# A change to a kernel

A Trainium2 kernel in raw Bass. Each change is traced through the code before it is run; then its result is given, and at the end why.

## The inputs

From the reference program:

~~~python
kernel_name = 'mk_seq_preln_d1_jaxref_r8_b5619e'
_drawn_inputs = setup_inputs
def setup_inputs(seed: int=0):
    np.random.seed(seed)
    _w = jnp.asarray
    def _L0_attn_setup():
        import jax, jax.numpy as jnp
        import numpy as np
        NUM_HEADS = 16
        key = jax.random.key(seed)
        ks = jax.random.split(key, 9)
        B, S, D = (2, 256, 256)
        scale = 1.0 / np.sqrt(D).astype(np.float32)
        x = jax.random.normal(ks[0], (B, S, D), jnp.float32)
        wq = jax.random.normal(ks[1], (D, D), jnp.float32) * scale
        wk = jax.random.normal(ks[2], (D, D), jnp.float32) * scale
        wv = jax.random.normal(ks[3], (D, D), jnp.float32) * scale
        wo = jax.random.normal(ks[4], (D, D), jnp.float32) * scale
        bq = jax.random.normal(ks[5], (D,), jnp.float32) * 0.02
        bk = jax.random.normal(ks[6], (D,), jnp.float32) * 0.02
        bv = jax.random.normal(ks[7], (D,), jnp.float32) * 0.02
        bo = jax.random.normal(ks[8], (D,), jnp.float32) * 0.02
        return {'x': x, 'wq': wq, 'bq': bq, 'wk': wk, 'bk': bk, 'wv': wv, 'bv': bv, 'wo': wo, 'bo': bo}
    _L0_attn_in = _L0_attn_setup()
    def _L0_ffn_setup():
        import jax, jax.numpy as jnp
        import numpy as np
        NUM_EXPERTS = 64
        TOP_K = 8
        HIDDEN = 256
        INTER = 128
        key = jax.random.key(seed)
        k1, k2, k3, k4 = jax.random.split(key, 4)
        scale = 1.0 / np.sqrt(HIDDEN)
        hidden_states = jax.random.normal(k1, (4, 256, HIDDEN), dtype=jnp.float32)
        gate_w = jax.random.normal(k2, (NUM_EXPERTS, HIDDEN), dtype=jnp.float32) * scale
        w13 = jax.random.normal(k3, (NUM_EXPERTS, 2 * INTER, HIDDEN), dtype=jnp.float32) * scale
        w2 = jax.random.normal(k4, (NUM_EXPERTS, HIDDEN, INTER), dtype=jnp.float32) * (1.0 / np.sqrt(INTER))
        return {'hidden_states': hidden_states, 'gate_w': gate_w, 'w13': w13, 'w2': w2}
    _L0_ffn_in = _L0_ffn_setup()
    _d = {'L0_attn_x': _L0_attn_in['x'], 'L0_attn_wq': _L0_attn_in['wq'], 'L0_attn_bq': _L0_attn_in['bq'], 'L0_attn_wk': _L0_attn_in['wk'], 'L0_attn_bk': _L0_attn_in['bk'], 'L0_attn_wv': _L0_attn_in['wv'], 'L0_attn_bv': _L0_attn_in['bv'], 'L0_attn_wo': _L0_attn_in['wo'], 'L0_attn_bo': _L0_attn_in['bo'], 'L0_ffn_gate_w': _L0_ffn_in['gate_w'], 'L0_ffn_w13': _L0_ffn_in['w13'], 'L0_ffn_w2': _L0_ffn_in['w2']}
    _x0 = _d['L0_attn_x']
    _d['L0_attn_x'] = jax.random.normal(jax.random.fold_in(jax.random.key(seed), 1), (8, 256, 256), dtype=_x0.dtype)
    del _x0
    return _d
def setup_inputs(seed=0):
    import zlib
    import numpy as np
    out = dict(_drawn_inputs(seed))
    spreads = {}
    factors = {'L0_attn_bq': 8.0, 'L0_attn_bk': 8.0, 'L0_attn_bv': 2.694, 'L0_attn_bo': 2.777}
    for name, (base, spread) in spreads.items():
        noise = np.random.default_rng([zlib.crc32(name.encode()), seed]).standard_normal(out[name].shape)
        drawn = base * np.exp(spread * noise) if base else spread * noise
        out[name] = jnp.asarray(drawn.astype(out[name].dtype))
    for name, factor in factors.items():
        out[name] = (out[name] * factor).astype(out[name].dtype)
    return out
~~~

## The kernel

This version passes the check below. Parts that the changes do not touch are left out, as marked.

~~~python
import numpy as np
import concourse.bass as bass
from concourse import mybir
from contextlib import ExitStack
NB, SEQ, D = 8, 256, 256
NH, HD = 16, 16
NE, TOPK, INTER = 64, 8, 128
P = 128
T = NB * SEQ
NT = T // P
QT = SEQ // P
DC = D // P
PAIRS = NH // 2
VW = HD + 1
CAPT = 3
PT = 108
CAP = CAPT * PT
REG = T + P
IDC, PRC = D, D + 1
RW = D + 1 + NE
DUMMY = CAP
WW = DC * 2 * INTER + D
EPS = 1e-5
SCALE = float(HD) ** -0.5
LOW = -1e30
RSQRT_MAGIC = 0x5F3759DF
LN_CUT = 6
LN_LINKS = LN_CUT + 2 * 3
OVT = -((CAP - T) // P)
MAX_OVER = 115
LOOP_B = (2, 6)
C_ID, C_LT, C_CAUSAL, C_BASE, C_EVEN, C_ODD, C_EIDX, C_IOTA, C_THR, C_END = (
    np.cumsum([0, P, P, P, NE, 1, 1, NE, 1, OVT]).tolist())
def program(nc, x, wq, wk, wv, wo, bqk, bv, bo, gate, experts, consts, ids, y):
    fp32, bf16, i32 = mybir.dt.float32, mybir.dt.bfloat16, mybir.dt.int32
    fp32r = mybir.dt.float32r
    ALU, ACT, AX = mybir.AluOpType, mybir.ActivationFunctionType, mybir.AxisListType
    routed = nc.dram_tensor("routed", [NE * REG, RW], fp32, kind="Internal").ap()
    acc = [nc.dram_tensor(f"acc{i}", [T + DUMMY, D], fp32, kind="Internal").ap() for i in range(2)]
    over_table = nc.dram_tensor("over_table", [P, 4], i32, kind="Internal").ap()
    ctx = ExitStack()
    with ctx:
        def sb(name, shape, dt=fp32):
            return ctx.enter_context(nc.sbuf_tensor(name, shape, dt))
        def sem(name):
            return ctx.enter_context(nc.semaphore(name))
        bank = [ctx.enter_context(nc.psum_tensor(f"bank{i}", [P, 512], fp32)) for i in range(8)]
        ps_s1, ps_s0, ps_t1, ps_t0, ps_o0, ps_o1, ps_x0, ps_x1 = bank
        ps_tx, ps_g, ps_u, ps_oa, ps_ob = (bank[0], bank[1]), bank[2], bank[3], (bank[4], bank[6]), (bank[5], bank[7])
        cst = sb("cst", [P, C_END])
        idt = sb("idt", [P, CAPT + NT], i32)
        ident = cst[:, C_ID:C_ID + P]
        ident_b = sb("ident_b", [P, P], bf16)
# ... lines 54 to 63 left out
        bos = sb("bos", [P, D])
        pad_rows = sb("pad_rows", [P, CAPT, RW])
        xall = sb("xall", [P, NT, D])
        xn = sb("xn", [P, QT, D])
# ... lines 68 to 88 left out
        rest = sb("rest", [P, QT, NE])
        chosen = sb("chosen", [P, QT, NE], bf16)
        seen = sb("seen", [P, NE], bf16)
        nmx = sb("nmx", [P, QT])
        elg = sb("elg", [P, QT, NE])
        esum = sb("esum", [P, QT])
        erec = sb("erec", [P, QT])
        place = sb("place", [P, QT, NE])
        slotf = sb("slotf", [P, QT, TOPK])
        slots = sb("slots", [P, NT, TOPK], i32)
        cnt = sb("cnt", [P, NE])
        gt = sb("gt", [P, NE, OVT])
        nov = sb("nov", [P, NE])
        onese = sb("onese", [P, NE])
        cum = sb("cum", [P, NE])
        ge = sb("ge", [P, NE])
        eq = sb("eq", [P, NE])
        ovv = sb("ovv", [P, 8])
        ovi = sb("ovi", [P, 4], i32)
        wexp = [sb(f"wexp{i}", [P, WW]) for i in range(4)]
        xt = [sb(f"xt{i}", [P, CAPT, RW]) for i in range(4)]
        xT = sb("xT", [P, DC, P])
        whi, wlo = ([sb(f"w{n}{i}", [P, WW], fp32r) for i in range(4)] for n in ("hi", "lo"))
        xhi, xlo = ([sb(f"x{n}{i}", [P, DC, CAP], fp32r) for i in range(2)] for n in ("hi", "lo"))
        hhi, hlo = ([sb(f"h{n}{i}", [P, CAP], fp32r) for i in range(2)] for n in ("hi", "lo"))
        sg = [sb(f"sg{i}", [P, CAP]) for i in range(2)]
        hT = [sb(f"hT{i}", [P, CAP]) for i in range(2)]
        osb = [sb(f"osb{i}", [P, CAPT, D]) for i in range(2)]
        tok = [sb(f"tok{i}", [P, CAPT], i32) for i in range(4)]
        wgt = [sb(f"wgt{i}", [P, CAPT]) for i in range(4)]
        s_x0, s_xrest, s_w, s_cst = sem("x_first"), sem("x_rest"), sem("weights_in"), sem("consts_in")
        pad_link, s_held = sem("pad_link"), sem("wait_held")
        s_prep, s_padrow, s_bkm = sem("consts_ready"), sem("pad_row_ready"), sem("key_bias_ready")
        xn_ready, xnT_ps, xnT_ready = sem("xn_ready"), sem("xnT_ps"), sem("xnT_ready")
        q_ps, k_ps, v_ps = sem("q_ps"), sem("k_ps"), sem("v_ps")
        q_ready, k_ready, v_ready = sem("q_ready"), sem("k_ready"), sem("v_ready")
        s1_done, s0_done = sem("s1_done"), sem("s0_done")
        nm1_ready, nm0_ready = sem("nm1_ready"), sem("nm0_ready")
        p1_ready, p0_ready = sem("p1_ready"), sem("p0_ready")
        t1_done, t0_done = sem("t1_done"), sem("t0_done")
        pt1_ready, pt0_ready, av_done = sem("pt1_ready"), sem("pt0_ready"), sem("av_done")
        norm_link, attn_ready, aT_ps, aT_ready = sem("norm_link"), sem("attn_ready"), sem("aT_ps"), sem("aT_ready")
        wo_ps, x2_ready, xb_ready = sem("wo_ps"), sem("x2_ready"), sem("xb_ready")
        bvw_ready, bias_ps, bias_ready = sem("bvw_ready"), sem("bias_ps"), sem("bias_ready")
        ln_link, st_done = sem("ln_link"), [sem("st1_done"), sem("st2_done")]
        xn2_ready, x2T_ps, x2T_ready = sem("xn2_ready"), sem("x2T_ps"), sem("x2T_ready")
        lg_ps, lg_read, top_link, mask_ready = sem("lg_ps"), sem("lg_read"), sem("top_link"), sem("mask_ready")
        e_ready, pr_link, probs_ready, rowx_ready = sem("e_ready"), sem("pr_link"), sem("probs_ready"), sem("rowx_ready")
        rank_ps, rank_read, sl_link, slots_ready = sem("rank_ps"), sem("rank_read"), sem("sl_link"), sem("slots_ready")
        prefill_done, acc_init = sem("prefill_done"), sem("acc_init")
        scattered = [sem(f"scattered{k}") for k in range(TOPK)]
        cnt_ps, ov_link, ov_ready, ov_stored = sem("cnt_ps"), sem("ov_link"), sem("ov_ready"), sem("ov_stored")
        w_in = [sem(f"w_in{i}") for i in range(4)]
        xt_in = [sem(f"xt_in{i}") for i in range(4)]
        tx_ps = [sem("tx0_ps"), sem("tx1_ps")]
        xh_ready, xl_ready = ([sem(f"x{n}{c}_ready") for c in range(DC)] for n in "hl")
        wh_ready, wl_ready, hh_ready, hl_ready = sem("wh_ready"), sem("wl_ready"), sem("hh_ready"), sem("hl_ready")
        g_ps, u_ps, sg_ready, h_ready = sem("g_ps"), sem("u_ps"), sem("sg_ready"), sem("h_ready")
        oa_ps, ob_ps, oa_out, ob_out = sem("oa_ps"), sem("ob_ps"), sem("oa_out"), sem("ob_out")
        added, tw_ready = [sem("added0"), sem("added1")], sem("tw_ready")
        v_pad, v_ld, v_tx, v_xT, v_gu, v_sg, v_h = (sem("v_" + n) for n in ("pad", "ld", "tx", "xT", "gu", "sg", "h"))
        v_o, v_osb, v_add = sem("v_o"), sem("v_osb"), sem("v_add")
        f_in, f_sum, f_out = [sem(f"f_in{i}") for i in range(4)], sem("f_sum"), sem("f_out")
        block = ctx.enter_context(nc.Block())
        def wait(eng, s, value):
            if not isinstance(value, int) or value > 0:
                eng.wait_ge(s, value)
        def carry_wait(eng):
            eng.sem_inc(s_held, 1)
        def batches(eng, step):
            lo, hi = LOOP_B
            for b in range(lo):
                step(b, b % 2, b)
            with eng.Fori(0, (hi - lo) // 2) as i:
                step(i * 2 + lo, 0, lo)
                step(i * 2 + lo + 1, 1, lo)
            for b in range(hi, NB + 2):
                step(b, b % 2, b)
        def expert_loop(eng, step):
            for k in range(4):
                step(0, k, k)
            with eng.Fori(1, NE // 4 - 1) as q:
                for k in range(4):
                    step(q, k, 4 + k)
            for e in range(NE - 4, NE + 1):
                step(e // 4, e % 4, e)
        def before(q, k):
            return (q, k - 1) if k else (q - 1, 3)
        def after(q, k):
            return (q, k + 1) if k < 3 else (q + 1, 0)
        def earlier_adds(q, k):
            return (q * 2 + k // 2) * (16 * CAPT)
        def unit(b, s):
            return b * PAIRS + s
        @block.sync
        def _(sp):
# ... lines 185 to 193 left out
            sp.wait_ge(s_padrow, 1)
            with sp.Fori(0, NE) as e:
                sp.dma_start(routed[bass.ds(e * REG, CAP), :].rearrange("(t p) d -> p t d", p=PT),
                             pad_rows[0:PT, :, :]).then_inc(prefill_done, 16)
            for t in range(0, NT, 2):
                sp.dma_start(acc[1][t * P:(t + 2) * P, :].rearrange("(t p) d -> p t d", p=P),
                             pad_rows[:, 0:2, 0:D]).then_inc(acc_init, 16)
            for a in acc:
                sp.dma_start(a[T:T + DUMMY, :].rearrange("(t p) d -> p t d", p=PT),
                             pad_rows[0:PT, :, 0:D]).then_inc(acc_init, 16)
            for e in range(4):
                sp.dma_start(wexp[e][:, :], experts[e]).then_inc(w_in[e], 16)
            with sp.Fori(0, NB) as b:
                at = sp.snap(b * SEQ)
                tile = sp.snap(b * QT)
                sp.wait_ge(x2_ready, b + 1)
                sp.dma_start(acc[0][bass.ds(at, SEQ), :].rearrange("(t p) d -> p t d", p=P),
                             xb[:, bass.ds(tile, QT), :]).then_inc(acc_init, 16)
            sp.wait_ge(ov_ready, 1)
            sp.dma_start(over_table, ovi[:, :]).then_inc(ov_stored, 16)
            for e in range(4):
                sp.wait_ge(scattered[TOPK - 1 - e], 16 * NT)
                sp.dma_start(xt[e][0:PT, :, :], routed[e * REG:e * REG + CAP, :].rearrange("(t p) d -> p t d", p=PT))\
                    .then_inc(xt_in[e], 16)
            for k in range(TOPK - 4):
                sp.wait_ge(scattered[k], 16 * NT)
            with sp.Fori(1, NE // 4) as q:
                for k in range(4):
                    row, wrow = sp.snap((q * 4 + k) * REG), sp.snap((q * 4 + k) * P)
                    used = sp.snap(q * 4 + (k - 3))
                    sp.wait_ge(tw_ready, used)
                    sp.dma_start(xt[k][0:PT, :, :], routed[bass.ds(row, CAP), :].rearrange("(t p) d -> p t d", p=PT))\
                        .then_inc(xt_in[k], 16)
                    sp.wait_ge(wl_ready, used)
                    sp.dma_start(wexp[k][:, :], experts.rearrange("e p w -> (e p) w")[bass.ds(wrow, P), :])\
                        .then_inc(w_in[k], 16)
            sp.wait_ge(ov_stored, 16)
            total = sp.value_load(over_table[0:1, 3:4], min_val=0, max_val=MAX_OVER)
            sp.wait_ge(tw_ready, NE - 3)
            sp.wait_ge(wl_ready, NE - 3)
            with sp.If(total > 0):
                with sp.Fori(0, total) as t:
                    row = sp.value_load(over_table[bass.ds(t, 1), 0:1], min_val=0, max_val=NE * REG - P)
                    e = sp.value_load(over_table[bass.ds(t, 1), 1:2], min_val=0, max_val=NE - 1)
                    pad = sp.value_load(over_table[bass.ds(t, 1), 2:3], min_val=0, max_val=NE * REG - P)
                    sp.dma_start(routed[bass.ds(pad, P), :], pad_rows[:, 0, :]).then_inc(v_pad, 16)
                    sp.dma_start(wexp[0][:, :], experts[bass.ds(e, 1)].rearrange("e p w -> (e p) w")).then_inc(v_ld, 16)
                    src, padded = routed[bass.ds(row, P), :], sp.snap(t * 16 + 16)
                    sp.wait_ge(v_pad, padded)
                    sp.dma_start(xt[0][:, 0, :], src).then_inc(v_ld, 16)
                    sp.wait_ge(v_add, t * 16 + 16)
                    carry_wait(sp)
            sp.wait_ge(added[0], 16 * CAPT * NE // 2)
            n, r = NT // 4, T // 4
            for a in range(2):
                if a == 1:
                    sp.wait_ge(added[1], 16 * CAPT * NE // 2)
                for c in range(4):
                    sp.dma_start((xb, rows)[a][:, n * c:n * c + n, 0:D],
                                 acc[a][r * c:r * c + r, :].rearrange("(t p) d -> p t d", p=P)).then_inc(f_in[c], 16)
            for c in range(4):
                sp.wait_ge(f_sum, c + 1)
                sp.dma_start(y[r * c:r * c + r, :].rearrange("(t p) d -> p t d", p=P),
                             xb[:, n * c:n * c + n, :]).then_inc(f_out, 16)
            sp.wait_ge(f_out, 64)
            sp.wait_ge(acc_init, 16 * (NT // 2 + 2 + NB))
        @block.gpsimd
        def _(pool):
            pool.wait_ge(bias_ready, 1)
            pool.wait_ge(s_x0, 16)
            pool.wait_ge(s_xrest, 16)
            for b in range(NB):
                pool.tensor_tensor(xb[:, b * QT:b * QT + QT, :], xall[:, b * QT:b * QT + QT, :],
                                   bos[:, :].unsqueeze(1).broadcast_to([P, QT, D]), ALU.add).then_inc(xb_ready, 1)
            pool.wait_ge(prefill_done, 16 * NE)
            for b in range(NB):
                pool.wait_ge(rowx_ready, b + 1)
                pool.wait_ge(probs_ready, b + 1)
                pool.wait_ge(slots_ready, b + 1)
                for k in reversed(range(TOPK)):
                    for t in range(b * QT, (b + 1) * QT):
                        pool.indirect_dma_start(
                            out=routed, out_offset=bass.IndirectOffsetOnAxis(ap=slots[:, t, k:k + 1], axis=0),
                            in_=rows[:, t, :], in_offset=None).then_inc(scattered[k], 16)
            pool.wait_ge(acc_init, 16 * (NT // 2 + 2 + NB))
            with pool.Fori(0, NE // 4) as q:
                for k in range(4):
                    pool.wait_ge(oa_out, q * 4 + k + 1)
                    pool.wait_ge(ob_out, q * 4 + k + 1)
                    carry_wait(pool)
                    for j in range(CAPT):
                        pool.indirect_dma_start(
                            out=acc[k % 2], out_offset=bass.IndirectOffsetOnAxis(
                                ap=tok[k][0:PT, j:j + 1], axis=0),
                            in_=osb[k % 2][0:PT, j, :], in_offset=None, compute_op=ALU.add).then_inc(added[k % 2], 16)
            pool.wait_ge(ov_stored, 16)
            total = pool.value_load(over_table[0:1, 3:4], min_val=0, max_val=MAX_OVER)
            pool.wait_ge(added[1], 16 * CAPT * NE // 2)
            with pool.If(total > 0):
                with pool.Fori(0, total) as t:
                    pool.wait_ge(v_osb, t + 1)
                    carry_wait(pool)
                    pool.indirect_dma_start(
                        out=acc[1], out_offset=bass.IndirectOffsetOnAxis(
                            ap=xt[0][:, 0, IDC:IDC + 1].bitcast(i32), axis=0),
                        in_=osb[0][:, 0, :], in_offset=None, compute_op=ALU.add).then_inc(v_add, 16)
        @block.tensor
        def _(pe):
            pe.wait_ge(s_prep, 1)
            pe.wait_ge(s_w, 16 * 8)
            def transposes(dst, src, n_tok):
                for c in range(DC):
                    for t in range(n_tok):
                        last = pe.transpose(dst[:, (c * n_tok + t) * P:(c * n_tok + t + 1) * P],
                                            src[:, t, c * P:(c + 1) * P], ident)
                return last
            def xn_transposes(b):
                wait(pe, xn_ready, b + 1)
                transposes(ps_x0, xn, QT).then_inc(xnT_ps, 1)
            def project(dst, w, done):
                for m in range(DC):
                    for c in range(DC):
                        last = pe.matmul(dst[:, m * SEQ:(m + 1) * SEQ], w[:, c, m * P:(m + 1) * P], xnT[:, c, :],
                                         start=(c == 0), stop=(c == DC - 1))
                last.then_inc(done, 1)
            def token_major(dst, src, w, done):
                n = w.shape[2]
                for t in range(QT):
                    for c in range(DC):
                        last = pe.matmul(dst[:, t * n:(t + 1) * n], src[:, c, t * P:(t + 1) * P], w[:, c, :],
                                         start=(c == 0), stop=(c == DC - 1))
                last.then_inc(done, 1)
# ... lines 326 to 341 left out
            def prob_transposes(s, u):
                wait(pe, p1_ready, u + 1)
                wait(pe, pt1_ready, u)
                for i, (h, kt) in enumerate(((0, 0), (0, 1), (1, 0))):
                    last = pe.transpose(ps_t1[:, i * P:(i + 1) * P], pr1[s % 2][:, h, kt * P:(kt + 1) * P], ident)
                last.then_inc(t1_done, 1)
                wait(pe, p0_ready, u + 1)
                wait(pe, pt0_ready, u)
                pe.transpose(ps_t0[:, 0:P], pr1[s % 2][:, 1, P:2 * P], ident)
                for h in range(2):
                    last = pe.transpose(ps_t0[:, (1 + h) * P:(2 + h) * P], pr0[s % 2][:, h, :], ident)
                last.then_inc(t0_done, 1)
# ... lines 354 to 444 left out
            def split_product(dst, w_at, x_at, w_parts, x_parts, chunks, swap=False):
                terms = [(c, i, j) for c in range(chunks) for i, j in ((0, 0), (0, 1), (1, 0))]
                for n, (c, i, j) in enumerate(terms):
                    a, b = w_parts[i][w_at(c)], x_parts[j][x_at(c)]
                    if swap:
                        a, b = b, a
                    last = pe.matmul(dst, a, b, start=(n == 0), stop=(n == len(terms) - 1))
                return last
            def turn(q, k):
                pe.wait_ge(xt_in[k], (q + 1) * 16)
                for c in range(DC):
                    wait(pe, xl_ready[c], q * 4 + k)
                for c in range(DC):
                    for j in range(CAPT):
                        last = pe.transpose(ps_tx[c][:, j * PT:(j + 1) * PT], xt[k][0:PT, j, c * P:(c + 1) * P],
                                            ident[0:PT, 0:PT])
                    last.then_inc(tx_ps[c], 1)
            pe.wait_ge(ov_ready, 1)
            turn(0, 0)
            def expert(q, k, n):
                e = q * 4 + k
                if n < NE - 1:
                    turn(*after(q, k))
                if n < NE:
                    pe.wait_ge(wl_ready, e + 1)
                    for c in range(DC):
                        pe.wait_ge(xl_ready[c], e + 1)
                    wait(pe, sg_ready, e)
                    for i, (dst, done) in enumerate(((ps_g, g_ps), (ps_u, u_ps))):
                        if i == 1:
                            wait(pe, h_ready, e)
                        split_product(dst[:, 0:CAP],
                                      lambda c: (slice(None), slice((2 * c + i) * INTER, (2 * c + i + 1) * INTER)),
                                      lambda c: (slice(None), c, slice(0, CAP)),
                                      (whi[k], wlo[k]), (xhi[k % 2], xlo[k % 2]), DC).then_inc(done, 1)
                if n > 0:
                    wait(pe, hl_ready, e)
                    wait(pe, oa_out, e - 2)
                    wait(pe, ob_out, e - 2)
                    kk = (k - 1) % 4
                    for j in range(CAPT):
                        dst = ps_oa[kk % 2][0:PT, j * D:(j + 1) * D] if j < 2 else ps_ob[kk % 2][0:PT, 0:D]
                        o = split_product(dst, lambda c: (slice(None), slice(DC * 2 * INTER, WW)),
                                          lambda c: (slice(None), slice(j * PT, (j + 1) * PT)),
                                          (whi[kk], wlo[kk]), (hhi[kk % 2], hlo[kk % 2]), 1, swap=True)
                        if j == 1:
                            o.then_inc(oa_ps, 1)
                    o.then_inc(ob_ps, 1)
            expert_loop(pe, expert)
            pe.wait_ge(ov_stored, 16)
            total = pe.value_load(over_table[0:1, 3:4], min_val=0, max_val=MAX_OVER)
            with pe.If(total > 0):
                with pe.Fori(0, total) as t:
                    pe.wait_ge(v_ld, t * 32 + 32)
                    for c in range(DC):
                        pe.wait_ge(xl_ready[c], NE)
                    pe.wait_ge(oa_out, NE - 1)
                    for c in range(DC):
                        o = pe.transpose(ps_tx[c][:, 0:P], xt[0][:, 0, c * P:(c + 1) * P], ident)
# ... lines 504 to 511 left out
                    pe.wait_ge(v_h, t + 1)
                    pe.matmul(ps_oa[0][:, 0:D], hT[0][:, 0:P], wexp[0][:, DC * 2 * INTER:WW],
                              start=True, stop=True).then_inc(v_o, 1)
        @block.scalar
        def _(act):
            act.wait_ge(s_w, 16 * 8)
            act.wait_ge(s_cst, 32)
            for h, mask in enumerate((C_EVEN, C_ODD)):
                act.activation(bkm[:, h, :], bqks[:, DC:2 * DC], ACT.Copy, scale=cst[:, mask:mask + 1])
            act.mul(bqs[:, :], bqks[:, 0:DC], SCALE).then_inc(s_bkm, 1)
            act.wait_ge(s_bkm, 1)
            def copy(dst, src, ready, done, value):
                wait(act, ready, value)
                act.copy(dst, src).then_inc(done, 1)
            def flat(a):
                return a[:, :, :].rearrange("p a b -> p (a b)")
            def q_out(b, par):
                wait(act, q_ps, b + 1)
                for m in range(DC):
                    last = act.activation(qT[par][:, m, :], ps_x0[:, m * SEQ:(m + 1) * SEQ], ACT.Identity,
                                          bias=bqs[:, m:m + 1], scale=SCALE)
                last.then_inc(q_ready, 1)
            def v_out(b, par):
                wait(act, v_ps, b + 1)
                act.copy(vt[par][:, :, :, 0:HD], ps_x1[:, :].rearrange("p (t h d) -> p t h d", t=QT, d=HD))\
                    .then_inc(v_ready, 1)
            def k_out(b, par):
                wait(act, k_ps, b + 1)
                for m in range(DC):
                    for h, mask in enumerate((C_EVEN, C_ODD)):
                        last = act.activation(kT[par][:, m, h, :], ps_x0[:, m * SEQ:(m + 1) * SEQ], ACT.Identity,
                                              bias=bkm[:, h, m:m + 1], scale=cst[:, mask:mask + 1])
                last.then_inc(k_ready, 1)
# ... lines 545 to 548 left out
            def step(b, par, n):
                now, pre, post, old = n < NB, n < NB - 1, 1 <= n <= NB, n >= 2
                for s in range(PAIRS):
# ... lines 552 to 568 left out
                    if s == 1 and old:
                        wait(act, xn2_ready, b - 1)
                        act.copy(rows[:, bass.ds((b - 2) * QT, QT), 0:D], xn2[:, :, :]).then_inc(rowx_ready, 1)
                    if s == 1 and pre:
                        copy(flat(xnT), ps_x0[:, :], xnT_ps, xnT_ready, b + 2)
                    if s == 1 and old:
                        copy(flat(x2T), ps_x1[:, :], x2T_ps, x2T_ready, b - 1)
                    if s == 2 and pre:
                        q_out(b + 1, 1 - par)
                    if s == 3 and pre:
                        k_out(b + 1, 1 - par)
                    if s == 4 and old:
                        wait(act, mask_ready, b - 1)
                        for t in range(QT):
                            last = act.activation(elg[:, t, :], lg[:, t, :], ACT.Exp, bias=nmx[:, t:t + 1], scale=1.0,
                                                  accum_out=esum[:, t:t + 1])
                        last.then_inc(e_ready, 1)
                    if s == 4 and post:
                        copy(flat(aT), ps_x1[:, :], aT_ps, aT_ready, b)
                    if s == 6 and pre:
                        v_out(b + 1, 1 - par)
            batches(act, step)
            def x_out(q, k):
                for c in range(DC):
                    act.wait_ge(tx_ps[c], q * 4 + k + 1)
                    wait(act, u_ps, q * 4 + (k - 1))
                    act.copy(xhi[k % 2][:, c, :], ps_tx[c][:, 0:CAP]).then_inc(xh_ready[c], 1)
            def w_out(q, k):
                act.wait_ge(w_in[k], (q + 1) * 16)
                wait(act, ob_ps, q * 4 + (k - 3))
                act.copy(whi[k][:, :], wexp[k][:, :]).then_inc(wh_ready, 1)
            x_out(0, 0)
            w_out(0, 0)
            def expert(q, k, n):
                e = q * 4 + k
                if n < NE - 1:
                    x_out(*after(q, k))
                if n < NE:
                    act.wait_ge(g_ps, e + 1)
                    act.activation(sg[k % 2][:, :], ps_g[:, 0:CAP], ACT.Silu).then_inc(sg_ready, 1)
                if n < NE - 1:
                    w_out(*after(q, k))
                if n < NE:
                    act.wait_ge(h_ready, e + 1)
                    wait(act, ob_ps, e - 1)
                    act.copy(hhi[k % 2][:, :], hT[k % 2][:, :]).then_inc(hh_ready, 1)
                if n > 0:
                    kk = (k - 1) % 4
                    act.wait_ge(oa_ps, e)
                    act.wait_ge(tw_ready, e)
                    wait(act, added[kk % 2], earlier_adds(*before(q, k)))
                    for j in range(2):
                        last = act.activation(osb[kk % 2][0:PT, j, :], ps_oa[kk % 2][0:PT, j * D:(j + 1) * D], ACT.Copy,
                                              scale=wgt[kk][0:PT, j:j + 1])
                    last.then_inc(oa_out, 1)
            expert_loop(act, expert)
            act.wait_ge(ov_stored, 16)
            total = act.value_load(over_table[0:1, 3:4], min_val=0, max_val=MAX_OVER)
            with act.If(total > 0):
                with act.Fori(0, total) as t:
                    act.wait_ge(v_gu, t + 1)
                    act.activation(sg[0][:, 0:P], ps_g[:, 0:P], ACT.Silu).then_inc(v_sg, 1)
        @block.vector
        def _(dve):
            dve.wait_ge(s_cst, 32)
            for dst, at in ((ident_b, C_ID), (before_b, C_LT), (causal_b, C_CAUSAL)):
                dve.tensor_copy(dst[:, :], cst[:, at:at + P])
            dve.memset(pad_rows[:, :, :].rearrange("p a b -> p (a b)"), 0.0).then_inc(pad_link, 1)
            for t in vt:
                dve.memset(t[:, :, :, :].rearrange("p a b c -> p (a b c)"), 1.0)
            dve.memset(ones_b[:, :], 1.0)
            dve.memset(onese[:, :], 1.0)
            dve.memset(seen[:, :], 0.0).then_inc(s_prep, 1)
            dve.tensor_copy(rows[:, :, IDC].bitcast(i32), idt[:, CAPT:CAPT + NT])
            dve.wait_ge(pad_link, 1)
            dve.tensor_copy(pad_rows[:, :, IDC].bitcast(i32), idt[:, 0:CAPT]).then_inc(s_padrow, 1)
            dve.wait_ge(s_w, 16 * 8)
            dve.tensor_copy(bvw[:, :, :], bvs[:, :].unsqueeze(2).broadcast_to([P, DC, P])).then_inc(bvw_ready, 1)
            def stats(half, src):
                carry_wait(dve)
                for t in range(QT):
                    last = dve.bn_stats(st6[:, half * QT + t, :], src(t))
                last.then_inc(st_done[half], 1)
            def chain(n, halves, part):
# ... lines 653 to 655 left out
                def linked(ins):
                    ins.then_inc(ln_link, 1)
                    at[0] = at[0] + 1
                    dve.wait_ge(ln_link, at[0])
                def newton():
                    linked(dve.tensor_tensor(tn[:, cols], rs[:, cols], rs[:, cols], ALU.mult))
                    linked(dve.tensor_tensor(tn[:, cols], tn[:, cols], hv[:, cols], ALU.mult))
                    linked(dve.scalar_tensor_tensor(rs[:, cols], tn[:, cols], 1.5, rs[:, cols], ALU.add, ALU.mult))
                if part == 0:
                    carry_wait(dve)
                    for c in range(lo, hi):
                        last = dve.bn_aggr(mv[:, c, :], st6[:, c, :])
                    linked(last)
                    dve.tensor_scalar(hv[:, cols], mv[:, cols, 1], EPS, -0.5, ALU.add, ALU.mult)
                    linked(dve.tensor_scalar(ve[:, cols], mv[:, cols, 1], EPS, None, ALU.add))
                    linked(dve.tensor_scalar(rs[:, cols].bitcast(i32), ve[:, cols].bitcast(i32), -0.5,
                                             float(RSQRT_MAGIC), ALU.mult, ALU.add))
                newton()
            def apply(half, src, dst, done):
                for t in range(QT):
                    c = half * QT + t
                    last = dve.tensor_scalar(dst[:, t, :], src(t), mv[:, c, 0:1], rs[:, c:c + 1],
                                             ALU.subtract, ALU.mult)
                last.then_inc(done, 1)
            def rows_of(x, b):
                return lambda t: x[:, b * QT + t, :]
            def norm1(b):
                stats(0, rows_of(xall, b))
                wait(dve, st_done[0], b + 1)
                chain(b, [0], 0)
                chain(b, [0], 1)
                chain(b, [0], 2)
                apply(0, rows_of(xall, b), xn, xn_ready)
# ... lines 689 to 693 left out
            dve.wait_ge(bias_ps, 1)
            dve.tensor_tensor(bos[:, :], ps_s1[:, 0:D], bos[:, :], ALU.add).then_inc(bias_ready, 1)
            def step(b, par, n):
                now, pre, post, old = n < NB, n < NB - 1, 1 <= n <= NB, n >= 2
# ... lines 698 to 700 left out
                for s in range(PAIRS):
                    u, sp_ = unit(b, s), s % 2
                    if now:
                        wait(dve, s1_done, u + 1)
                        dve.reduce_max(nm[:, sp_, 0:2], ps_s1[:, :].rearrange("p (h k) -> p h k", h=2),
                                       axis=AX.X, negate=True).then_inc(nm1_ready, 1)
                        wait(dve, s0_done, u + 1)
                        dve.reduce_max(nm[:, sp_, 2:4], ps_s0[:, 0:2 * P].rearrange("p (h k) -> p h k", h=2),
                                       axis=AX.X, negate=True).then_inc(nm0_ready, 1)
                    if (now and (n, s) != (0, 0)) or (n == NB and s == 0):
                        wait(dve, t1_done, u)
# ... lines 712 to 714 left out
                    if s == 3 and old:
                        wait(dve, lg_ps, b - 1)
                        dve.tensor_copy(lg[:, :, :].rearrange("p a b -> p (a b)"), ps_x1[:, 0:QT * NE]).then_inc(lg_read, 1)
                        wait(dve, lg_read, b - 1)
                        carry_wait(dve)
                        for t in range(QT):
                            last = dve.max(top[:, t, :], lg[:, t, :])
                        last.then_inc(top_link, 1)
                        wait(dve, top_link, b * 2 - 3)
                        dve.tensor_scalar(nmx[:, :], top[:, :, 0], -1.0, None, ALU.mult)
                        for t in range(QT):
                            last = dve.match_replace(rest[:, t, :], top[:, t, :], lg[:, t, :], -3e38)
# ... lines 727 to 741 left out
                    if s == 5 and old:
# ... lines 743 to 745 left out
                        for t in range(QT):
                            last = dve.tensor_scalar(rows[:, (b - 2) * QT + t, PRC:RW], elg[:, t, :], erec[:, t:t + 1],
                                                     None, ALU.mult)
                        last.then_inc(probs_ready, 1)
                    if s == 5 and post:
                        wait(dve, wo_ps, b)
                        wait(dve, xb_ready, b)
                        mine = xb[:, bass.ds((b - 1) * QT, QT), :]
                        dve.tensor_tensor(mine, ps_x0[:, :].rearrange("p (t d) -> p t d", d=D), mine, ALU.add)\
                            .then_inc(x2_ready, 1)
                        wait(dve, x2_ready, b)
# ... lines 757 to 774 left out
                    if s == 4 and old:
                        wait(dve, rank_ps, b - 1)
                        dve.tensor_tensor(place[:, :, :], ps_x0[:, 0:QT * NE].rearrange("p (t e) -> p t e", e=NE),
                                          cst[:, C_BASE:C_BASE + NE].unsqueeze(1).broadcast_to([P, QT, NE]),
                                          ALU.add).then_inc(rank_read, 1)
                        dve.tensor_tensor(seen[:, :], seen[:, :], chosen[:, 0, :], ALU.add).then_inc(sl_link, 1)
                        wait(dve, rank_read, b - 1)
                        dve.tensor_tensor(place[:, :, :], place[:, :, :], chosen[:, :, :], ALU.mult).then_inc(sl_link, 1)
                        wait(dve, sl_link, b * 3 - 5)
                        dve.tensor_tensor(seen[:, :], seen[:, :], chosen[:, 1, :], ALU.add)
                        wait(dve, sl_link, b * 3 - 4)
                        carry_wait(dve)
                        for t in range(QT):
                            last = dve.max(slotf[:, t, :], place[:, t, :])
                        last.then_inc(sl_link, 1)
                        wait(dve, sl_link, b * 3 - 3)
                        dve.tensor_scalar(slots[:, bass.ds((b - 2) * QT, QT), :], slotf[:, :, :], -1.0, None,
                                          ALU.add).then_inc(slots_ready, 1)
                    if s == 2 and next_:
                        stats(0, rows_of(xall, b + 2))
            batches(dve, step)
            links = [0]
            def linked(ins):
                ins.then_inc(ov_link, 1)
                links[0] += 1
                dve.wait_ge(ov_link, links[0])
            dve.wait_ge(cnt_ps, 1)
            linked(dve.tensor_copy(cnt[:, :], ps_x0[:, 0:NE]))
            linked(dve.tensor_tensor(gt[:, :, :], cnt[:, :].unsqueeze(2).broadcast_to([P, NE, OVT]),
                                     cst[:, C_THR:C_THR + OVT].unsqueeze(1).broadcast_to([P, NE, OVT]), ALU.is_gt))
            linked(dve.reduce_sum(nov[:, :], gt[:, :, :], axis=AX.X))
            linked(dve.tensor_tensor_scan(cum[:, :], onese[:, :], nov[:, :], 0.0, ALU.mult, ALU.add))
            linked(dve.tensor_scalar(ge[:, :], cum[:, :], cst[:, C_IOTA:C_IOTA + 1], None, ALU.is_le))
            dve.reduce_sum(ovv[:, 1:2], ge[:, :], axis=AX.X)
            linked(dve.tensor_tensor(ge[:, :], ge[:, :], nov[:, :], ALU.mult))
            linked(dve.reduce_sum(ovv[:, 4:5], ge[:, :], axis=AX.X))
            linked(dve.tensor_scalar(eq[:, :], cst[:, C_EIDX:C_EIDX + NE], ovv[:, 1:2], None, ALU.is_equal))
            linked(dve.tensor_tensor(eq[:, :], eq[:, :], cnt[:, :], ALU.mult))
            linked(dve.reduce_sum(ovv[:, 5:6], eq[:, :], axis=AX.X))
            linked(dve.tensor_tensor(ovv[:, 6:7], cst[:, C_IOTA:C_IOTA + 1], ovv[:, 4:5], ALU.subtract))
            linked(dve.tensor_scalar(ovv[:, 6:7], ovv[:, 6:7], float(P), float(CAP), ALU.mult, ALU.add))
            linked(dve.scalar_tensor_tensor(ovv[:, 0:1], ovv[:, 1:2], float(REG), ovv[:, 6:7], ALU.mult, ALU.add))
            linked(dve.scalar_tensor_tensor(ovv[:, 2:3], ovv[:, 1:2], float(REG), ovv[:, 5:6], ALU.mult, ALU.add))
            linked(dve.tensor_copy(ovv[:, 3:4], cum[:, NE - 1:NE]))
            dve.tensor_copy(ovi[:, :], ovv[:, 0:4]).then_inc(ov_ready, 1)
            def x_out(q, k):
                for c in range(DC):
                    dve.wait_ge(xh_ready[c], q * 4 + k + 1)
                    dve.tensor_tensor(xlo[k % 2][:, c, :], ps_tx[c][:, 0:CAP], xhi[k % 2][:, c, :].bitcast(fp32),
                                      ALU.subtract).then_inc(xl_ready[c], 1)
            def w_out(q, k):
                dve.wait_ge(wh_ready, q * 4 + k + 1)
                dve.tensor_tensor(wlo[k][:, :], wexp[k][:, :], whi[k][:, :].bitcast(fp32),
                                  ALU.subtract).then_inc(wl_ready, 1)
            x_out(0, 0)
            w_out(0, 0)
            def expert(q, k, n):
                e = q * 4 + k
                if n < NE - 1:
                    x_out(*after(q, k))
                if n < NE:
                    dve.wait_ge(sg_ready, e + 1)
                    dve.wait_ge(u_ps, e + 1)
                    dve.tensor_tensor(hT[k % 2][:, :], sg[k % 2][:, :], ps_u[:, 0:CAP], ALU.mult).then_inc(h_ready, 1)
                    if n >= 4:
                        dve.wait_ge(added[k % 2], earlier_adds(q - 1, k) + 16 * CAPT)
                    if n < NE - 1:
                        w_out(*after(q, k))
                    dve.wait_ge(hh_ready, e + 1)
                    dve.tensor_tensor(hlo[k % 2][:, :], hT[k % 2][:, :], hhi[k % 2][:, :].bitcast(fp32),
                                      ALU.subtract).then_inc(hl_ready, 1)
                    dve.tensor_copy(tok[k][0:PT, :], xt[k][0:PT, :, IDC].bitcast(i32))
                    dve.tensor_copy(wgt[k][0:PT, :], xt[k][0:PT, :, bass.ds(e + PRC, 1)].rearrange("p j o -> p (j o)"))\
                        .then_inc(tw_ready, 1)
                if n > 0:
                    kk = (k - 1) % 4
                    dve.wait_ge(tw_ready, e)
                    dve.wait_ge(ob_ps, e)
                    wait(dve, added[kk % 2], earlier_adds(*before(q, k)))
                    dve.tensor_scalar(osb[kk % 2][0:PT, 2, :], ps_ob[kk % 2][0:PT, 0:D],
                                      wgt[kk][0:PT, 2:3], None, ALU.mult).then_inc(ob_out, 1)
            expert_loop(dve, expert)
            dve.wait_ge(ov_stored, 16)
            total = dve.value_load(over_table[0:1, 3:4], min_val=0, max_val=MAX_OVER)
            with dve.If(total > 0):
                with dve.Fori(0, total) as t:
                    e = dve.value_load(over_table[bass.ds(t, 1), 1:2], min_val=0, max_val=NE - 1)
                    dve.wait_ge(v_tx, t + 1)
                    for c in range(DC):
                        last = dve.tensor_copy(xT[:, c, :], ps_tx[c][:, 0:P])
                    last.then_inc(v_xT, 1)
                    dve.wait_ge(v_sg, t + 1)
                    dve.tensor_tensor(hT[0][:, 0:P], sg[0][:, 0:P], ps_u[:, 0:P], ALU.mult).then_inc(v_h, 1)
                    dve.wait_ge(added[0], 16 * CAPT * NE // 2)
                    dve.wait_ge(v_o, t + 1)
                    dve.tensor_scalar(osb[0][:, 0, :], ps_oa[0][:, 0:D], xt[0][:, 0, bass.ds(e + PRC, 1)], None,
                                      ALU.mult).then_inc(v_osb, 1)
            for c in range(4):
                n = NT // 4
                mine = xb[:, n * c:n * c + n, :]
                dve.wait_ge(f_in[c], 32)
                dve.tensor_tensor(mine, mine, rows[:, n * c:n * c + n, 0:D], ALU.add).then_inc(f_sum, 1)
def kernel(**inputs):
    import concourse.bacc as bacc
    from concourse import mybir as mb
    from concourse.bass_utils import run_bass_kernel_spmd
    a = {k: np.asarray(v) for k, v in inputs.items()}
    w13, w2 = a["L0_ffn_w13"], a["L0_ffn_w2"]
    w13t = np.transpose(w13.reshape(NE, 2 * INTER, DC, P), (0, 3, 2, 1)).reshape(NE, P, DC * 2 * INTER)
    experts = np.concatenate([w13t, np.transpose(w2, (0, 2, 1))], axis=2)
    bq, bk = a["L0_attn_bq"].reshape(DC, P), a["L0_attn_bk"].reshape(DC, P)
    p = np.arange(P)
    consts = np.zeros((P, C_END), np.float32)
    consts[:, C_ID:C_ID + P] = np.eye(P)
    consts[:, C_LT:C_LT + P] = p[:, None] < p[None, :]
    consts[:, C_CAUSAL:C_CAUSAL + P] = np.where(p[None, :] > p[:, None], LOW, 0.0)
    consts[:, C_BASE:C_BASE + NE] = np.arange(NE) * REG + 1
    consts[:, C_EVEN] = p % 32 < HD
# ... lines 893 to 895 left out
    consts[:, C_THR:C_THR + OVT] = CAP + P * np.arange(OVT)
    ids = np.concatenate([T + np.minimum(p, PT - 1)[:, None] + PT * np.arange(CAPT), p[:, None] + P * np.arange(NT)], axis=1)
    arrays = {
        "x": a["L0_attn_x"].reshape(T, D),
        "wq": a["L0_attn_wq"].T, "wk": a["L0_attn_wk"].T, "wv": a["L0_attn_wv"].T, "wo": a["L0_attn_wo"].T,
        "bqk": np.stack([*bq, *bk], axis=1), "bv": np.stack([*a["L0_attn_bv"].reshape(DC, P)], axis=1), "bo": a["L0_attn_bo"][None, :],
        "gate": a["L0_ffn_gate_w"].T, "experts": experts, "consts": consts, "ids": ids.astype(np.int32),
    }
    arrays = {k: np.ascontiguousarray(v) for k, v in arrays.items()}
    nc = bacc.Bacc("TRN2", target_bir_lowering=False, num_devices=1)
    args = {k: nc.dram_tensor(k + "_dram", v.shape, mb.dt.from_np(v.dtype), kind="ExternalInput").ap()
            for k, v in arrays.items()}
    args["y"] = nc.dram_tensor("y_dram", (T, D), mb.dt.float32, kind="ExternalOutput").ap()
# ... lines 909 to 912 left out
~~~

## The check

Each version is built for the chip and then run in the instruction-level simulator with its race detector on. The run must end, and the outputs must be finite and agree with the reference within bounds. A version can fail by a data race, a semaphore race, a deadlock, NaN or inf, wrong values, a read of memory that it has not written, or a refusal by the build. The simulator fills memory that was never written with NaN and refuses most reads of bytes that still belong to an earlier tile.

## Change 1, to the kernel above

~~~diff
--- before.py
+++ after.py
@@ -113,7 +113,7 @@
         hhi, hlo = ([sb(f"h{n}{i}", [P, CAP], fp32r) for i in range(2)] for n in ("hi", "lo"))
         sg = [sb(f"sg{i}", [P, CAP]) for i in range(2)]
         hT = [sb(f"hT{i}", [P, CAP]) for i in range(2)]
-        osb = [sb(f"osb{i}", [P, CAPT, D]) for i in range(2)]
+        osb = [sb(f"osb{i}", [P, CAPT, D]) for i in range(4)]
         tok = [sb(f"tok{i}", [P, CAPT], i32) for i in range(4)]
         wgt = [sb(f"wgt{i}", [P, CAPT]) for i in range(4)]
         s_x0, s_xrest, s_w, s_cst = sem("x_first"), sem("x_rest"), sem("weights_in"), sem("consts_in")
@@ -276,16 +276,21 @@
                             out=routed, out_offset=bass.IndirectOffsetOnAxis(ap=slots[:, t, k:k + 1], axis=0),
                             in_=rows[:, t, :], in_offset=None).then_inc(scattered[k], 16)
             pool.wait_ge(acc_init, 16 * (NT // 2 + 2 + NB))
-            with pool.Fori(0, NE // 4) as q:
+            def add(q, k):
+                pool.wait_ge(oa_out, q * 4 + k + 1)
+                pool.wait_ge(ob_out, q * 4 + k + 1)
+                wait(pool, added[k % 2], earlier_adds(q, k))
+                carry_wait(pool)
+                for j in range(CAPT):
+                    pool.indirect_dma_start(
+                        out=acc[k % 2], out_offset=bass.IndirectOffsetOnAxis(
+                            ap=tok[k][0:PT, j:j + 1], axis=0),
+                        in_=osb[k][0:PT, j, :], in_offset=None, compute_op=ALU.add).then_inc(added[k % 2], 16)
+            for k in range(4):
+                add(0, k)
+            with pool.Fori(1, NE // 4) as q:
                 for k in range(4):
-                    pool.wait_ge(oa_out, q * 4 + k + 1)
-                    pool.wait_ge(ob_out, q * 4 + k + 1)
-                    carry_wait(pool)
-                    for j in range(CAPT):
-                        pool.indirect_dma_start(
-                            out=acc[k % 2], out_offset=bass.IndirectOffsetOnAxis(
-                                ap=tok[k][0:PT, j:j + 1], axis=0),
-                            in_=osb[k % 2][0:PT, j, :], in_offset=None, compute_op=ALU.add).then_inc(added[k % 2], 16)
+                    add(q, k)
             pool.wait_ge(ov_stored, 16)
             total = pool.value_load(over_table[0:1, 3:4], min_val=0, max_val=MAX_OVER)
             pool.wait_ge(added[1], 16 * CAPT * NE // 2)
@@ -599,6 +604,7 @@
                 act.copy(whi[k][:, :], wexp[k][:, :]).then_inc(wh_ready, 1)
             x_out(0, 0)
             w_out(0, 0)
+            w_out(0, 1)
             def expert(q, k, n):
                 e = q * 4 + k
                 if n < NE - 1:
@@ -606,8 +612,8 @@
                 if n < NE:
                     act.wait_ge(g_ps, e + 1)
                     act.activation(sg[k % 2][:, :], ps_g[:, 0:CAP], ACT.Silu).then_inc(sg_ready, 1)
-                if n < NE - 1:
-                    w_out(*after(q, k))
+                if n < NE - 2:
+                    w_out(*after(*after(q, k)))
                 if n < NE:
                     act.wait_ge(h_ready, e + 1)
                     wait(act, ob_ps, e - 1)
@@ -616,9 +622,8 @@
                     kk = (k - 1) % 4
                     act.wait_ge(oa_ps, e)
                     act.wait_ge(tw_ready, e)
-                    wait(act, added[kk % 2], earlier_adds(*before(q, k)))
                     for j in range(2):
-                        last = act.activation(osb[kk % 2][0:PT, j, :], ps_oa[kk % 2][0:PT, j * D:(j + 1) * D], ACT.Copy,
+                        last = act.activation(osb[kk][0:PT, j, :], ps_oa[kk % 2][0:PT, j * D:(j + 1) * D], ACT.Copy,
                                               scale=wgt[kk][0:PT, j:j + 1])
                     last.then_inc(oa_out, 1)
             expert_loop(act, expert)
@@ -828,6 +833,7 @@
                                   ALU.subtract).then_inc(wl_ready, 1)
             x_out(0, 0)
             w_out(0, 0)
+            w_out(0, 1)
             def expert(q, k, n):
                 e = q * 4 + k
                 if n < NE - 1:
@@ -838,8 +844,8 @@
                     dve.tensor_tensor(hT[k % 2][:, :], sg[k % 2][:, :], ps_u[:, 0:CAP], ALU.mult).then_inc(h_ready, 1)
                     if n >= 4:
                         dve.wait_ge(added[k % 2], earlier_adds(q - 1, k) + 16 * CAPT)
-                    if n < NE - 1:
-                        w_out(*after(q, k))
+                    if n < NE - 2:
+                        w_out(*after(*after(q, k)))
                     dve.wait_ge(hh_ready, e + 1)
                     dve.tensor_tensor(hlo[k % 2][:, :], hT[k % 2][:, :], hhi[k % 2][:, :].bitcast(fp32),
                                       ALU.subtract).then_inc(hl_ready, 1)
@@ -850,8 +856,7 @@
                     kk = (k - 1) % 4
                     dve.wait_ge(tw_ready, e)
                     dve.wait_ge(ob_ps, e)
-                    wait(dve, added[kk % 2], earlier_adds(*before(q, k)))
-                    dve.tensor_scalar(osb[kk % 2][0:PT, 2, :], ps_ob[kk % 2][0:PT, 0:D],
+                    dve.tensor_scalar(osb[kk][0:PT, 2, :], ps_ob[kk % 2][0:PT, 0:D],
                                       wgt[kk][0:PT, 2:3], None, ALU.mult).then_inc(ob_out, 1)
             expert_loop(dve, expert)
             dve.wait_ge(ov_stored, 16)
~~~

### Trace

1. The hunks in order.
   - `osb` grows from 2 to 4 tensors of `[P, 3, 256]` fp32.
   - Pool: the add body becomes `add(q, k)`. It gains `wait(pool, added[k % 2], earlier_adds(q, k))`, reads `osb[k]`, and peels q=0 out of the loop.
   - Scalar: an extra `w_out(0, 1)` in the prologue, and `w_out` runs two experts ahead under `n < NE - 2`. The `added` wait before the `osb` write is gone, and the write goes to `osb[kk]`.
   - Vector: the same three edits, for `wlo` and for column block 2 of `osb`.

2. Space. Each `osb` tensor takes 3*256*4 = 3072 B per partition, so growth is 6144 B. The large printed tensors are `whi`/`wlo` 24576, `wexp` 12288, `xt` 15408, `xall` 16384, `osb` 12288, `xhi`/`xlo` 10368, and `hhi`/`hlo` 5184. The declarations of `rows`, `xb` and the attention buffers are among the left-out lines, so the total cannot be formed. The growth is modest against about 208 KiB usable. A small doubt stays.

3. Does `osb[kk]` get overwritten while an accumulating DMA still reads it? Step n writes the output of expert n-1 into slot (n-1)%4, whose previous user is expert n-5. On Vector, step n-1 ran `dve.wait_ge(added[k % 2], earlier_adds(q - 1, k) + 16 * CAPT)`, which names expert n-5.
   - n=5: expert 4 goes to slot 0. Step 4 (q=1, k=0) waited for 0+48, which is expert 0.
   - n=34: expert 33 goes to slot 1. Step 33 (q=8, k=1) waited for 14*48+48 = 720, which is the 15 odd experts 1 to 29. Expert 29 is 33-4.
   - n=64: expert 63 goes to slot 3. Step 63 (q=15, k=3) waited for (28+1)*48+48 = 1440, which is the 30 odd experts through 59.
   
   For n up to 4 the slots are fresh. Vector's own write is therefore ordered.

4. Scalar has no `added` wait left. What holds its write of blocks 0 and 1? `act.wait_ge(tw_ready, e)` at step e needs the e-th `tw_ready` increment, from Vector's `wgt` copy for expert e-1. That copy stands behind Vector's `added` wait for expert e-5 at step e-1. At e=5, `tw_ready` >= 5 implies `added[0]` >= 48. The chain runs from DMA completion through Vector to Scalar, and it is exactly the slot's previous reader.

5. The removed waits also kept expert e's adds behind those of expert e-2 in the same `acc`. The Trainium skill's DMA page says an accumulate reads its destination and writes it later, and that queue order does not protect it; a wait for the full semaphore count does. The new Pool wait supplies this.
   - (0,0) and (0,1): value 0, skipped.
   - (0,2): 48, so expert 0 is in. (0,3): 48 on `added[1]`, so expert 1.
   - (1,0): 96, experts 0 and 2. (8,1): 16*48 = 768, the 16 odd experts through 31.
   - (15,3): 31*48 = 1488, odd experts through 61.
   
   Each wait precedes `carry_wait` and the three DMAs, so different experts' adds into one `acc` never overlap.

6. Within one expert the three DMAs remain concurrent. Real tokens occur once per expert, and `ids` gives padding rows T + min(p,107) + 108*j, distinct over the 108 partitions and three blocks used. No destination is shared.

7. Can an `added` wait be met by the wrong increments? Vector's value for expert e-4 is reached while expert e-2's adds may be queued. Those DMAs are not issued until Pool has seen that same full value, so no increment of e-2 can fill a gap left by e-4. At e=6, 96 on `added[0]` must be experts 0 and 2, because expert 4 waits for 96. The final waits need all 32*48 = 1536 increments, so they are unambiguous.

8. `tok[k]` and `wgt[k]`: Vector overwrites them at step e after `added` shows expert e-4 complete. Pool issued those adds after `oa_out` and `ob_out` >= e-3, so both readers of `wgt[k]` are done as well. The wait survives for every n >= 4.

9. Weight look-ahead on Scalar. Step e calls `w_out` for expert e+2 and overwrites `whi[(e+2)%4]`, last used by expert e-2. Its `wait(act, ob_ps, q * 4 + (k - 3))` evaluates to e-1, meaning experts 0 to e-2 are finished. At step 2, expert 4 waits for `ob_ps` 1, expert 0. At step 61, expert 63 waits for 60, expert 59. The slot is free.

10. `wlo` has no direct `ob_ps` wait. Vector waits `wh_ready` >= e+3, incremented by Scalar's copy that followed the `ob_ps` wait, so it inherits the ordering. Calls are 0, 1, then 2 to 63 on both engines, 64 in all, and `n < NE - 2` stops after step 61. `after(*after(q, 2))` gives (q+1, 0), and from k=3 it gives (q+1, 1). PE's `wl_ready` >= e+1 still names expert e.

11. `wexp` reload: SP waits `wl_ready` >= e-3, hence expert e-4's subtraction, which itself follows the `whi` copy. Earlier consumption only releases this sooner. Overflow loads `wexp[0]` at `wl_ready` >= 61, which covers expert 60, that slot's last user.

12. Deadlock through the deeper look-ahead? Scalar at step e needs `w_in` for expert e+2. SP first issues the `xt` load, needing `tw_ready` >= e-1, then waits `wl_ready` >= e-1. Both come from Vector through step e-2. That step needs `hh_ready` >= e-1 and `wh_ready` >= e+1, from Scalar's step e-2. At e=2: expert 4's load needs both counts at 1. Vector step 0 gives `tw_ready` 1 after Scalar's w_out(2) and hh copy. Scalar's `ob_ps` >= e-1 comes from PE step e-1, needing `hl_ready` >= e-1 from Vector step e-2. All edges point backwards.

13. Within step e, Vector issues `h_ready` before waiting for `wh_ready`, and Scalar makes the `whi` copy before waiting for `h_ready`. Vector's `added` wait for e-4 needs Pool, which needs outputs from step e-3 and `added` for e-6. No ring closes. In the prologue `w_out(0, 1)` needs only the early `w_in[1]` load, and its `ob_ps` value -2 is skipped.

14. Overflow path: Vector writes `osb[0]` after `added[0]` reaches 1536, covering every expert that used that slot. Pool reads `osb[0]` after `v_osb`, and adds to `acc[1]` only after `added[1]` is full. Names agree on both sides. Engines and memories of all operands are unchanged in kind: `osb[kk]` is SBUF fp32 read by the same indirect DMA.

15. Weighing: the riskiest new access is Scalar's write to `osb[kk]` with no direct `added` wait, closed by `act.wait_ge(tw_ready, e)` behind Vector's `added` wait. The removed `acc` ordering returns in `add`. Only the uncounted SBUF total leaves doubt. The forecast is that the version passes.

Verdict before the run: it passes the check (chance of passing: 92 in 100).

### Result

The version passed the check.

## Why change 1 passed

A near version failed with a data race:

~~~text
RaceCondition: Single-core race (core 0)
READ(acc0) without proper synchronization with prior op WRITE(acc0) that updates added0 to 16, but this READ only waited on added0 >= 0. Both are SDMA packets (numbered per (queue, engine) ring, over the whole run, in the order their producers registered them): prior is packet #128 on SWDGE queue 0 (qPoolDynamic) engine 0; current is packet #134 on SWDGE queue 0 (qPoolDynamic) engine 0: same ring (engine 0), but no packet from #128 up to (not including) #134 carries DMB, and a bit on the later packet itself orders nothing before it. Remedy: DMB on the earlier packet (or one between them) if th [cut]
[cut]
~~~

From that version to this one:

~~~diff
--- before.py
+++ after.py
@@ -277,14 +277,19 @@
                             in_=rows[:, t, :], in_offset=None).then_inc(scattered[k], 16)
             pool.wait_ge(acc_init, 16 * (NT // 2 + 2 + NB))
-            with pool.Fori(0, NE // 4) as q:
+            def add(q, k):
+                pool.wait_ge(oa_out, q * 4 + k + 1)
+                pool.wait_ge(ob_out, q * 4 + k + 1)
+                wait(pool, added[k % 2], earlier_adds(q, k))
+                carry_wait(pool)
+                for j in range(CAPT):
+                    pool.indirect_dma_start(
+                        out=acc[k % 2], out_offset=bass.IndirectOffsetOnAxis(
+                            ap=tok[k][0:PT, j:j + 1], axis=0),
+                        in_=osb[k][0:PT, j, :], in_offset=None, compute_op=ALU.add).then_inc(added[k % 2], 16)
+            for k in range(4):
+                add(0, k)
+            with pool.Fori(1, NE // 4) as q:
                 for k in range(4):
-                    pool.wait_ge(oa_out, q * 4 + k + 1)
-                    pool.wait_ge(ob_out, q * 4 + k + 1)
-                    carry_wait(pool)
-                    for j in range(CAPT):
-                        pool.indirect_dma_start(
-                            out=acc[k % 2], out_offset=bass.IndirectOffsetOnAxis(
-                                ap=tok[k][0:PT, j:j + 1], axis=0),
-                            in_=osb[k][0:PT, j, :], in_offset=None, compute_op=ALU.add).then_inc(added[k % 2], 16)
+                    add(q, k)
             pool.wait_ge(ov_stored, 16)
             total = pool.value_load(over_table[0:1, 3:4], min_val=0, max_val=MAX_OVER)
~~~

The change most easily breaks at two expert outputs being accumulated into the same `acc[k % 2]`. Before it, Scalar and Vector waited on `added[kk % 2]` before writing `osb`, so an expert's adds could not be issued until all earlier adds into that `acc` had landed. With four `osb` tensors both waits go. The line that keeps the order is Pool's `wait(pool, added[k % 2], earlier_adds(q, k))`: expert 2 waits for 48, all three of expert 0's DMAs.

The near version lacks that line and keeps the four slots. Its message reports a READ of `acc0` that waited only on `added0 >= 0` after a WRITE taking `added0` to 16. Likely the pair is expert 0's first add and an add of expert 2. Vector's remaining `added` wait starts at `n >= 4`, too late for it.

The deciding rule is in the Trainium skill's DMA page: an accumulate reads its destination and writes it later, so the next has to wait for the earlier DMA's completion, here by its full semaphore count. The message agrees: both packets share one ring, and the later read is still not ordered after the earlier write.

`osb` reuse holds through Vector's `earlier_adds(q - 1, k) + 16 * CAPT` wait, which Pool's new wait keeps unambiguous (step 7), and Scalar's `tw_ready` wait.

On a chip. No chip run of this version is shown, and a pass in the simulator leaves that open.

The trace in hindsight. The forecast was right. Step 5 decided it: it found that the removed waits also ordered the adds into one `acc`, and recounted the new Pool wait as 48 for expert 2, 768 for expert 33 and 1488 for expert 63. Step 15 ranks the `osb` write as riskiest, whereas the near run broke on `acc0`; step 5 had already closed that. Step 2 rested on left-out declarations; the pass settles that the space suffices. The ring-of-waits question of steps 12 and 13 is settled by the run ending. The overflow path of step 14 may not have been exercised: nothing printed shows its count.

To carry over. When more output buffers let the waits on an accumulating DMA's semaphore be dropped, check whether those waits also kept successive accumulates into one DRAM tensor apart, and find the full-count wait before issue that replaces them.
